# A change to a kernel

A Trainium2 kernel in raw Bass. Each change is traced through the code before it is run; then its result is given, and at the end why.

## The inputs

From the reference program:

~~~python
kernel_name = 'mk_adaln_d1_jaxref_r4_2ade34'
~~~

The reference program's inputs, by name, type and shape:

~~~text
L0_attn_x: float32 [2, 2048, 256]
L0_attn_qkv_w: float32 [768, 256]
L0_attn_out_w: float32 [256, 256]
L0_attn_hex_w: float32 [6, 256]
L0_attn_hamming_lambda_logit: float32 []
L0_attn_q6_w: float32 [6, 256]
L0_attn_transforms: float32 [7, 6, 6]
L0_attn_transform_weights: float32 [16, 7]
L0_attn_scale_logit: float32 []
L0_attn_sips_alpha: float32 [1]
L0_attn_sips_beta: float32 [1]
L0_ffn_rw1: float32 [256, 1024]
L0_ffn_rb1: float32 [1024]
L0_ffn_rw2: float32 [1024, 8]
L0_ffn_rb2: float32 [8]
L0_ffn_w1: float32 [8, 256, 1024]
L0_ffn_b1: float32 [8, 1024]
L0_ffn_w2: float32 [8, 1024, 256]
L0_ffn_b2: float32 [8, 256]
L0_c: float32 [2, 256]
L0_wmod: float32 [256, 1536]
~~~

## The kernel

This version passes the check below. Parts that the changes do not touch are left out, as marked.

~~~python
from contextlib import ExitStack
import concourse.bass as bass
from concourse import mybir
ACT = mybir.ActivationFunctionType
ALU = mybir.AluOpType
F32 = mybir.dt.float32
F32R = mybir.dt.float32r
U32 = mybir.dt.uint32
AX_X = mybir.AxisListType.X
ds = bass.ds
P = 128
B, T, D, H, HD, NT, HEX = 2, 2048, 256, 16, 16, 7, 6
NTOK = B * T
HID, E, TOPK = 1024, 8, 2
KC = D // P
BLK = 512
TPB = BLK // P
NBLK = T // BLK
NTILE = NTOK // P
HG = 4
NG = H // HG
NIT = B * NG
ROWS = 64
HROWS = 2 * HEX
BIAS_ROWS = 4 * HROWS + 2
VW = 32
# ... lines 27 to 31 left out
VOID = E * REGION
# ... lines 33 to 35 left out
N_RBLK = B * NBLK
LOW_EARLY, LOW_LATE = (0, 3, 1, 2, 4), (5, 6, 7)
assert TPB == 4
N_BLK = B * NBLK
BLOCKS = [(i // NBLK, i % NBLK) for i in range(N_BLK)]
ITERS = [(i, g) for i in range(N_BLK) for g in range(NG)]
def block_steps(qb):
    k = TPB * qb
    late = lambda j, column: (k + j, column, j * P, BLK - j * P)
    return [[(kt, 0, 0, BLK)] for kt in range(k)] + [
        [late(0, 0)], [late(3, 0), late(1, P)], [late(2, 2 * P)]]
STEPS = [(it, pieces) for it, (i, _) in enumerate(ITERS) for pieces in block_steps(BLOCKS[i][1])]
NSTEP = len(STEPS)
FIRST = [min(s for s, (n, _) in enumerate(STEPS) if n == it) for it in range(len(ITERS))]
LAST = [max(s for s, (n, _) in enumerate(STEPS) if n == it) for it in range(len(ITERS))]
DIAG = [s for it in range(len(ITERS)) for s in range(LAST[it] - 2, LAST[it] + 1)]
MASKS_BEFORE = {s: n for n, s in enumerate(DIAG)}
PE_LEAD = 3
DVE_LEAD = 2
NBUF = 4
PARTS = ["T0", "T1", "C", "Q0", "L", "Q1", "Q2", "V0", "Q3", "V1", "G"]
EARLY = 2
START = {i: FIRST[i * NG] for i in range(N_BLK)}
HEAD_PARTS = [(0, o) for o in PARTS] + [(1, o) for o in PARTS[:-1]]
PIECES = [(o, half) for o in PARTS for half in ((None,) if o in ("T0", "T1", "L") else (0, 1))]
LAST_CLOSE = FIRST[(N_BLK - 1) * NG - 1] - 7
CLOSES = {i: min(FIRST[i * NG - 1] - 7, LAST_CLOSE * (i - 1) // (N_BLK - EARLY)) for i in range(EARLY, N_BLK)}
OPENS = {i: CLOSES.get(i - 1, 1) for i in range(EARLY, N_BLK)}
SLOT = {0: [(1, "G", None)]}
OUTS = range(N_BLK - 1)
OUT_PIECES = [("P0", 0), ("P0", 1), ("P1", 0), ("P1", 1)]
NORM_PARTS = 5
EARLY_OUT, LANDING = 14, 6
taken = 0
for i in range(EARLY, N_BLK):
    for n, (o, half) in enumerate(PIECES):
        even = OPENS[i] + n * (CLOSES[i] - OPENS[i]) // len(PIECES)
        step = taken + (CLOSES[i] - OPENS[i] > len(PIECES)) if half == 1 else max(even, taken + 1)
        SLOT.setdefault(step, []).append((i, o, half))
        taken = step
NEAR_KEYS = {LAST[it] - PE_LEAD + d for it in range(len(ITERS)) for d in range(-1, 3)}
DEN_AT, RECIP_AT, INV_AT, OUT_LOAD_AT, SHARE_AT, STATS_AT, SEED_AT, X1_AT, LN_AT, H2_AT = ({} for _ in range(10))
inverted = loadable = 0
def clear_of(step, taken):
    while step in taken:
        step += 1
    return step
# ... lines 83 to 90 stand in the diff
    step = load + LANDING + (3 if i else 7)
    for n in range(2):
        while step in SLOT or step + 1 in SLOT:
            step += 1
        SLOT[step], SLOT[step + 1] = [(i, f"P{n}", 0)], [(i, f"P{n}", 1)]
        STATS_AT[step + 4] = (i, n)
        step += 2
    SEED_AT[step + 4], X1_AT[step + 3] = i, i
    step += 5
    for part in range(NORM_PARTS):
        step = clear_of(step, DIAG)
        LN_AT[step] = (i, part)
        step += 1
    H2_AT[step + 2] = i
    loadable = step + 4
DONE_AT = {s: [(i, o) for i, o, half in SLOT[s] if half != 0] for s in SLOT}
PART_ORDER = HEAD_PARTS + [part for s in sorted(SLOT) for part in DONE_AT[s]]
PART_NUMBER = {part: n for n, part in enumerate(PART_ORDER)}
EMPTIED = {part: sum(o != "C" for _, o in PART_ORDER[:n + 1]) for n, part in enumerate(PART_ORDER)}
POOL_LAG = 3
FILL_AT = {}
for s in range(NSTEP):
    if s not in SLOT:
        last = max(n for n in SLOT if n < s)
        i, o, half = SLOT[last][-1]
        assert half != 0
        FILL_AT[s] = (i, o)
NORM_AT = {}
# ... lines 119 to 125 stand in the diff
URGENT = {"gate": 1, "share": 1, "norm": 1, "ln": 2, "split": 3}
PIECE_OF = {"C": "codes", "L": "lattice", "G": "guard"}
POOL_JOBS, JOB_DONE = {}, {}
pending = []
for s in range(NSTEP):
    fresh = []
    for i, o in DONE_AT.get(s - POOL_LAG, []):
        if o in PIECE_OF:
            fresh += [(PIECE_OF[o], i, n) for n in range(len(COST[PIECE_OF[o]]))]
        elif o[0] == "Q":
            fresh.append(("heads", i, int(o[1])))
    fresh += [("norm", i, t) for i, t in NORM_AT.get(s, [])]
    if s in SHARE_AT:
        fresh += [("share", SHARE_AT[s], k) for k in range(KC)]
        if SHARE_AT[s] % NBLK == 0:
            fresh.insert(0, ("gate", SHARE_AT[s], 0))
    if s in LN_AT:
        fresh.append(("ln",) + LN_AT[s])
    if s == ROWS_FREE + 4:
        fresh += [("split", 0, n) for n in range(4)]
    pending = sorted(pending + fresh, key=lambda job: URGENT.get(job[0], 0))
    room = 1.9 if s in DIAG else 3.4
    while pending:
        kind, i, n = pending[0]
        cost = COST[kind][n % len(COST[kind])]
        short = BLOCKS[ITERS[STEPS[s][0]][0]][1] == 0
        if cost > room and (s in POOL_JOBS or s in DIAG and cost > 2.4 and not short):
            break
        POOL_JOBS.setdefault(s, []).append(pending.pop(0))
        JOB_DONE[kind, i, n] = s
        room -= cost
assert not pending
LAST_JOB = {"C": ("codes", 3), "L": ("lattice", 1), "G": ("guard", 0)}
STORE_AT = {}
for s in DONE_AT:
    for i, o in DONE_AT[s]:
        if o == "V1":
            STORE_AT.setdefault(s + POOL_LAG + 1, []).append((i, o))
        elif o in LAST_JOB or o[0] == "Q":
            kind, n = LAST_JOB.get(o, ("heads", int(o[1]) if o[0] == "Q" else 0))
            if (kind, i, n) in JOB_DONE:
                STORE_AT.setdefault(JOB_DONE[kind, i, n] + 1 + (i > EARLY), []).append((i, o))
H2_AT = {JOB_DONE["ln", i, NORM_PARTS - 1] + 1: i for i in OUTS}
LAST_SPLIT = JOB_DONE["split", 0, 3]
BACK_AT = {max(LAST_SPLIT + 2, max(s for s, i in H2_AT.items() if i == N_BLK - 3) + 2): (0, N_BLK - 2),
# ... lines 171 to 188 stand in the diff
    return min(column for _, column, _, _ in STEPS[step][1])
def build(nc, a, out):
    dram = {}
    def scratch(name, shape, dt=F32):
        dram[name] = nc.dram_tensor(name, shape, dt, kind="Internal").ap()
    scratch("q_split", (B * H * 2 * HD, T))
    scratch("k_split", (B * H * 2 * HD, T))
    scratch("lat_split", (B * H * 4 * HEX, T))
    scratch("soft_split", (B * 4 * HEX, T))
    scratch("code_split", (B * 2 * 4 * HEX, T))
    scratch("guard_split", (B * H * 2, T))
    scratch("v_rows", (B * T, H * VW))
    scratch("o_t", (NIT * P, T))
    scratch("inv_rows", (B * H, T))
    scratch("h2_rows", (NTOK, D))
    scratch("x_rows", (VOID + P, PAY))
    with ExitStack() as ctx:
        sb = lambda scope, n, shape, dt=F32: scope.enter_context(nc.sbuf_tensor(n, shape, dt))
# ... lines 207 to 221 left out
        with ExitStack() as c1:
# ... lines 223 to 227 left out
            with ExitStack() as c2:
# ... lines 229 to 237 left out
                stage_front(nc, a, dram, modrow, ident, scal, shift, rstd, lattice, rows_sb, front, wo, den, ln,
                            rw1_hi, rw1_lo, x1_stored, h2_back, out)
            stage_router(nc, a, dram, modrow, ident, rows_sb, w2_raw, w2_split, w2_in, out, wo, den, ln, rw1_hi, rw1_lo,
                         tile_expert, expert_f, tile_row, x1_stored, h2_back)
        stage_experts(nc, a, dram, modrow, ident, rows_sb, tile_expert, expert_f, tile_row, w2_raw, w2_split, w2_in, w2_low,
                      out)
HAM, SCALE, ALPHA, BETA, SIG_HAM, SIG_SCALE, HALF_LAM, LAT_SCALE, INV_BETA, ROOM = range(10)
def borrowed(rows_sb):
# ... lines 246 to 255 left out
    v_st = borrow(TPB * H * VW).rearrange("p (t h v) -> p t h v", t=TPB, h=H)
    return wqkv, wcode, x_blk, xn, h, h_t, v_st
def stage_modulation(nc, a, modrow, ident, scal, shift, rstd, lattice, rows_sb, front):
    with ExitStack() as ctx:
        sb = lambda n, s, dt=F32: ctx.enter_context(nc.sbuf_tensor(n, s, dt))
        sem = lambda n: ctx.enter_context(nc.semaphore(n))
# ... lines 262 to 287 left out
        def _(sp):
# ... lines 289 to 300 left out
            for i in range(EARLY):
                row = BLOCKS[i][0] * T + BLOCKS[i][1] * BLK
                sp.dma_start(x_blk[:, i, :, :], a["x"][row:row + BLK, :].rearrange("(t p) d -> p t d", p=P)
# ... lines 304 to 310 left out
        def _(act):
# ... lines 312 to 321 left out
            for b in range(B):
                cols = slice((b * 6 + 2) * D, (b * 6 + 4) * D)
# ... lines 324 to 336 left out
        def _(dve):
            done = [0]
            def then_wait(ins):
                done[0] += 1
                ins.then_inc(chain, 1)
                dve.wait_ge(chain, done[0])
# ... lines 343 to 370 left out
            for t in range(NT):
                dst = lat3 if t == 0 else lat_term[:, :, :]
                then_wait(dve.tensor_tensor(dst, trans[:, t:t + 1, :].broadcast_to([HEX, H, HEX]),
# ... lines 374 to 391 left out
            for b in range(B):
                for part in range(6):
                    cols = slice((b * 6 + part) * D, (b * 6 + part + 1) * D)
# ... lines 395 to 398 left out
def output_views(dram, i):
    b, c = BLOCKS[i]
    cols = slice(c * BLK, (c + 1) * BLK)
    o = dram["o_t"].rearrange("(z h v) t -> z h v t", h=H, v=VW)
    inv = dram["inv_rows"].rearrange("(z h) t -> z h t", h=H)
    spread = lambda ap: ap.rearrange("z h (s u) -> (z h) s u", u=H * BLK // P)
    sums = [o[b:b + 1, k * H // KC:(k + 1) * H // KC, 0:HD, cols].rearrange("z h v t -> (z h) v t") for k in range(KC)]
    wide = [inv[b:b + 1, k * H // KC:(k + 1) * H // KC, cols].rearrange("z h (o t) -> (z h) o t", o=1
                                                                       ).broadcast_to([H // KC, HD, BLK])
            for k in range(KC)]
    return sums, spread(o[b:b + 1, :, HD, cols]), spread(inv[b:b + 1, :, cols]), wide
# ... lines 410 to 423 left out
def stage_front(nc, a, dram, modrow, ident, scal, shift, rstd, lattice, rows_sb, front, wo, den, ln,
                rw1_hi, rw1_lo, x1_stored, h2_back, out):
    with ExitStack() as ctx:
        sb = lambda n, s, dt=F32: ctx.enter_context(nc.sbuf_tensor(n, s, dt))
        ps = lambda n, s: ctx.enter_context(nc.psum_tensor(n, s, F32))
        sem = lambda n: ctx.enter_context(nc.semaphore(n))
        right = lambda n, s, dt=F32: ctx.enter_context(nc.sbuf_tensor(n, s, dt, side="right"))
        k_st = right("k_st", [P, 2, HG // 2, T], F32R)
        probs = right("probs", [P, NBUF, HG, BLK])
        work = right("work", [P, KC * HID], F32)
        q_mv = sb("q_mv", [P, 2, HG // 2, BLK], F32R)
        w_st = sb("w_st", [P, SLOTS_W, BLK], F32R)
        u_mv = sb("u_mv", [P, 2, HG // 2, BLK], F32R)
        v_sb = sb("v_sb", [P, 2, T // P, HG * VW])
# ... lines 438 to 453 left out
        g_hi = sb("g_hi", [H, BLK], F32R)
        g_lo = sb("g_lo", [H, BLK], F32R)
        x_o = sb("x_o", [P, TPB, D])
        num = qk_hi[:, 2:4, :].bitcast(F32)
        inv_w = qk_lo[:, 2:4, :].bitcast(F32)
        h2 = inv_w.rearrange("p k (z d) -> p (k z) d", d=D)
        raw_ps = ps("raw_ps", [P, HG, BLK])
        bil_ps = ps("bil_ps", [P, 2, BLK])
        o_ps = ps("o_ps", [P, BLK])
        part_ps = ps("part_ps", [P, BLK])
        pad_ready, ones_ready = sem("pad_ready"), sem("ones_ready")
        h_ready, part_mm, emptied, code_ready, hi_ready = (
            sem("h_ready"), sem("part_mm"), sem("emptied"), sem("code_ready"), sem("hi_ready"))
        w_ready, s_ready, code_used, soft_abs_ready, lo_ready, lat_ready, lat_abs_ready, g_ready = (
            sem("w_ready"), sem("s_ready"), sem("code_used"), sem("soft_abs_ready"), sem("lo_ready"),
            sem("lat_ready"), sem("lat_abs_ready"), sem("g_ready"))
        first_hi, first_lat = sem("first_hi"), sem("first_lat")
# ... lines 471 to 477 stand in the diff
        raw_mm, bil_mm, pv_mm = sem("raw_mm"), sem("bil_mm"), sem("pv_mm")
        tanh_ready, sum_ready, exp_ready, mask_ready = (
            sem("tanh_ready"), sem("sum_ready"), sem("exp_ready2"), sem("mask_ready"))
        o_ready = sem("o_ready")
        gate_done, wo_in, wo_ready, den_in, inv_ready, inv_stored, o_back, x_o_in = (
            sem("gate_done"), sem("wo_in"), sem("wo_ready"), sem("den_in"), sem("inv_ready"), sem("inv_stored"),
            sem("o_back"), sem("x_o_in"))
        share_ready, stats_ready, seed_ready, h2_ready, h2_stored = (
            sem("share_ready"), sem("stats_ready"), sem("seed_ready"), sem("h2_ready"), sem("h2_stored"))
        rw_in, rw1_split = sem("rw_in"), sem("rw1_split")
        o_stored = [sem(f"o_stored{p}") for p in range(2)]
        block = ctx.enter_context(nc.Block())
        N_QK, N_W, N_S, N_L, N_G, N_V = 2, 4, 4, 4, 2, 1
        N_KEYS, N_BIAS, N_CODES = 10, 6, 2
        N_EARLY = 5
        early_banks = [part_ps[:, :]] + [raw_ps[:, hd, :] for hd in range(HG)]
        def bank_of(part):
# ... lines 495 to 507 left out
        def part_rows(name, sides, parts, n, side, part, b, c):
            view = dram[name].rearrange("(z h q r) t -> z h q r t", h=sides, q=parts, r=n)
            return view[b:b + 1, side, part, :, c * BLK:(c + 1) * BLK].rearrange("z h r t -> (z h) r t")
        def store_heads(eng, i, m):
            b, c = BLOCKS[i]
            at = m if i < EARLY else m % 2
            for part, src in enumerate((qk_hi, qk_lo)):
                eng.dma_start(part_rows("q_split" if m < 2 else "k_split", H, 2, HD,
                                        slice((m % 2) * 8, (m % 2) * 8 + 8), part, b, c),
                              src[:, at, :].bitcast(F32)).then_inc(st_qk[m], 16)
        def normalise(eng, then_wait, i, t):
            b, c = BLOCKS[i]
            tile = b * (NBLK * TPB) + c * TPB + t
# ... lines 521 to 531 left out
        def _(sp):
            def load_rows(i):
                b, c = BLOCKS[i]
                if i >= 2:
                    sp.wait_ge(h_ready, TPB * (i - 1))
                row = b * T + c * BLK
                sp.dma_start(x_blk[:, i % 2, :, :], a["x"][row:row + BLK, :].rearrange("(t p) d -> p t d", p=P)
                             ).then_inc(x_in[i % 2], 16)
            def store(i, o):
                b, c = BLOCKS[i]
                if o == "C":
                    sp.wait_ge(w_ready, i + 1)
                    for part in range(4):
                        sp.dma_start(part_rows("code_split", 2, 4, HEX, slice(0, 2), part, b, c),
                                     (w_hi, w_lo, w_lo, w_hi)[part][:, :].bitcast(F32)).then_inc(st_w, 16)
                    sp.wait_ge(s_ready, i + 1)
                    for part in range(4):
                        sp.dma_start(part_rows("soft_split", 1, 4, HEX, slice(0, 1), part, b, c),
                                     (s_hi, s_lo)[part % 2][HEX:HROWS, :].bitcast(F32)).then_inc(st_s, 16)
                elif o[0] == "Q":
                    m = int(o[1])
                    if i < EARLY:
                        sp.wait_ge(emptied, EMPTIED[i, o])
                    else:
                        sp.wait_ge(lo_ready, 4 * (i - EARLY) + m + 1)
                    store_heads(sp, i, m)
                elif o == "L":
                    sp.wait_ge(lat_ready, i + 1)
                    for part in range(4):
                        sp.dma_start(part_rows("lat_split", H, 4, HEX, slice(0, H), part, b, c),
                                     (l_hi, l_lo)[part % 2][:, :].bitcast(F32)).then_inc(st_l, 16)
                elif o == "V1":
                    sp.wait_ge(emptied, EMPTIED[i, "V1"])
                    row = b * T + c * BLK
                    sp.dma_start(dram["v_rows"][row:row + BLK, :].rearrange("(n p) v -> p n v", p=P),
                                 v_st[:, :, :, :].rearrange("p t h v -> p t (h v)")).then_inc(st_v, 16)
                elif o == "G":
                    sp.wait_ge(g_ready, i + 1)
                    for part, src in enumerate((g_hi, g_lo)):
                        dst = part_rows("guard_split", H, 2, 1, slice(0, H), part, b, c)
                        sp.dma_start(dst.rearrange("h r t -> (h r) t"), src[:, :].bitcast(F32)).then_inc(st_g, 16)
            def heads(name, n, i, g, cols):
                row = (BLOCKS[i][0] * H + g * HG) * n
                return dram[name][row:row + HG * n, cols]
# ... lines 576 to 597 stand in the diff
                p, n = it % 2, 4 * HEX
                own = slice(c * BLK, (c + 1) * BLK)
                if it >= 2:
                    sp.wait_ge(bil_mm, HG * (LAST[it - 2] + 1))
                sp.wait_ge(st_l, 16 * N_L * (i + 1))
                sp.wait_ge(st_s, 16 * N_S * (i + 1))
                sp.wait_ge(st_g, 16 * N_G * (i + 1))
                lat = heads("lat_split", n, i, g, own).rearrange("(j z r) t -> z r j t", z=2, r=n)
                gd = heads("guard_split", 2, i, g, own).rearrange("(j z r) t -> z r j t", z=2, r=2)
                sf = dram["soft_split"][b * n:(b + 1) * n, own].rearrange("r (o t) -> r o t", o=1)
                load = lambda dst, src: sp.dma_start(dst.bitcast(F32), src).then_inc(bias_in[p], 16)
                for z in range(2):
                    row = z * ROWS
                    load(u_mv[row:row + n, p, :, :], lat[z])
                    load(u_mv[row + n:row + 2 * n, p, :, :], sf.broadcast_to([n, HG // 2, BLK]))
                    load(u_mv[row + 2 * n:row + BIAS_ROWS, p, :, :], gd[z])
# ... lines 614 to 625 stand in the diff
                n = 2 * 4 * HEX
                if i:
                    sp.wait_ge(codes_in, 16 * N_CODES * i)
                if i >= SLOTS_W:
                    sp.wait_ge(bil_mm, HG * (LAST[NBLK * NG - 1] + 1))
                sp.wait_ge(st_w, 16 * N_W * (i + 1))
                for z in range(2):
                    sp.dma_start(w_st[z * ROWS:z * ROWS + n, i % SLOTS_W, :].bitcast(F32),
                                 dram["code_split"][b * n:(b + 1) * n, c * BLK:(c + 1) * BLK]).then_inc(codes_in, 16)
            def store_out(it):
                i, g = ITERS[it]
                b, c = BLOCKS[i]
                row = (b * NG + g) * P
                sp.wait_ge(o_ready, it + 1)
                sp.dma_start(dram["o_t"][row:row + P, c * BLK:(c + 1) * BLK], o_sb[:, it % 2, :]
                             ).then_inc(o_stored[it % 2], 16)
            def load_den(i):
                for p in range(2):
# ... lines 644 to 646 left out
                sp.dma_start(den[:, 0, :], output_views(dram, i)[1]).then_inc(den_in, 16)
# ... lines 648 to 651 left out
            def store_inverse(i):
                sp.wait_ge(inv_ready, i + 1)
                sp.dma_start(output_views(dram, i)[2], den[:, 1, :]).then_inc(inv_stored, 16)
            def load_output(i):
                sums, _, _, wide = output_views(dram, i)
# ... lines 657 to 660 left out
                else:
                    sp.wait_ge(gate_done, 1)
                    for m in range(4):
                        sp.wait_ge(st_qk[m], 16 * N_QK * EARLY)
# ... lines 665 to 675 left out
            def store_h2(i):
                sp.wait_ge(h2_ready, i + 1)
                sp.dma_start(dram["h2_rows"][i * BLK:(i + 1) * BLK, :].rearrange("(t p) d -> p t d", p=P), h2[:, :, :]
                             ).then_inc(h2_stored, 16)
            def load_router_weights():
                last = N_BLK - 1
                multiplied(sp, last, "G")
                sp.wait_ge(emptied, EMPTIED[last, "G"])
                sp.wait_ge(g_ready, N_BLK)
                for stored, n in ((st_v, N_V), (st_w, N_W), (st_s, N_S), (st_l, N_L)):
                    sp.wait_ge(stored, 16 * n * N_BLK)
                sp.dma_start(rows_sb[:, 0:KC * HID].rearrange("p (k n) -> p k n", k=KC),
                             a["rw1"].rearrange("(k p) n -> p k n", p=P)).then_inc(rw_in, 16)
            def load_rows_back(first, end):
                sp.wait_ge(rw1_split, 4)
                sp.wait_ge(h2_stored, 16 * end)
                sp.dma_start(rows_sb[:, first * TPB * PAY:end * TPB * PAY].rearrange("p (n d) -> p n d", d=PAY)[:, :, 0:D],
                             dram["h2_rows"][first * BLK:end * BLK, :].rearrange("(n p) d -> p n d", p=P)
                             ).then_inc(h2_back, 16)
# ... lines 695 to 700 stand in the diff
            store(0, "G")
            load_bias(0)
# ... lines 703 to 718 stand in the diff
                    for o in ("Q0", "Q1", "Q2", "Q3", "C", "L", "V1"):
                        store(1, o)
                for i, o in STORE_AT.get(s, []):
                    store(i, o)
                if s in ROWS_AT:
                    load_rows(ROWS_AT[s])
                if s == ROWS_FREE:
                    load_router_weights()
                if s - 1 in LAST:
                    store_out(LAST.index(s - 1))
                if s in DEN_AT:
                    load_den(DEN_AT[s])
                if s in INV_AT:
                    store_inverse(INV_AT[s])
                if s in OUT_LOAD_AT:
                    if OUT_LOAD_AT[s] % NBLK == 0:
                        load_gate_weights(OUT_LOAD_AT[s])
# ... lines 736 to 742 left out
            store_out(len(ITERS) - 1)
            for s in o_stored:
                sp.wait_ge(s, 16 * len(ITERS) // 2)
        @block.gpsimd
        def _(pool):
            done = [0]
            def then_wait(ins):
                done[0] += 1
                ins.then_inc(pool_chain, 1)
                pool.wait_ge(pool_chain, done[0])
# ... lines 753 to 790 left out
            def split_heads(i, m):
                pool.wait_ge(emptied, EMPTIED[i, f"Q{m}"])
                if m >= 2:
                    pool.wait_ge(st_qk[m - 2], 16 * N_QK * (i + 1))
                elif i > EARLY:
                    pool.wait_ge(st_qk[m + 2], 16 * N_QK * i)
                else:
                    pool.wait_ge(st_qk[m], 16 * N_QK * i)
# ... lines 799 to 801 left out
                pool.wait_ge(lo_ready, 4 * (i - EARLY) + m + 1)
# ... lines 803 to 810 left out
            def mask(s):
                pool.wait_ge(exp_ready, s + 1)
                for _, column, _, _ in STEPS[s][1]:
                    tri = probs[:, s % NBUF, :, column:column + P]
                    ins = pool.affine_select(out=tri, in_=tri, compare_op=ALU.is_ge, fill=0.0, base=0,
                                             pattern=[[0, HG], [1, P]], channel_multiplier=-1)
                ins.then_inc(mask_ready, 1)
            def gate_weights(i):
                b = BLOCKS[i][0]
# ... lines 820 to 830 left out
            def second_norm(i, part):
                b = BLOCKS[i][0]
# ... lines 833 to 849 left out
            def split_router_weights(n):
                cols = slice(n // 2 * HID, (n // 2 + 1) * HID)
# ... lines 852 to 858 left out
            def piece(kind, i, n):
# ... lines 860 to 863 left out
                elif kind == "heads":
# ... lines 865 to 890 left out
            pool.memset(v_st[:, :, :, HD:VW], 1.0).then_inc(ones_ready, 1)
            pool.memset(w_st[:, :, :].bitcast(F32), 1.0).then_inc(pad_ready, 1)
            for i in range(EARLY):
                low_codes(i)
                low_lattice(i)
            whole("norm", EARLY)
            for s in range(NSTEP):
                if s in MASKS_BEFORE:
                    mask(s)
                for kind, i, n in POOL_JOBS.get(s, []):
                    piece(kind, i, n)
        @block.tensor
        def _(pe):
            def project(i, o, half=None):
                bank = bank_of((i, o))
                halves = (0, 1) if half is None else (half,)
                if half != 1:
                    emptied_before(pe, (i, o))
                if o[0] == "T":
# ... lines 910 to 932 left out
                elif o[0] == "P":
                    pe.wait_ge(wo_ready, BLOCKS[i][0] + 1)
# ... lines 935 to 940 left out
                elif o == "G":
                    if 0 in halves:
                        pe.wait_ge(lat_abs_ready, i + 1)
                        mm = pe.matmul(bank[0:H, :], head_sum[:, :], lat_abs[:, :], start=True, stop=False)
                    if 1 in halves:
                        pe.wait_ge(soft_abs_ready, i + 1)
                        mm = pe.matmul(bank[0:H, :], soft_sum[:, :], soft_abs[:, :], start=False, stop=True)
                if half != 0:
                    mm.then_inc(part_mm, 1)
            def keep_clock(part):
                i, o = part
                if o == "C":
                    pe.matmul(part_ps[ROWS:P, :], ident[:, ROWS:P], modrow[:, 0:BLK], start=True, stop=True)
                else:
                    pe.wait_ge(emptied, EMPTIED[i, o])
                    pe.matmul(part_ps[:, :], ident[:, :], modrow[:, 0:BLK], start=True, stop=True)
            def raw_scores(s):
# ... lines 958 to 971 stand in the diff
                it, pieces = STEPS[s]
                i, _ = ITERS[it]
                p, b = it % 2, BLOCKS[i][0]
                codes = lambda kt: w_st[:, (b * NBLK + kt // TPB) % SLOTS_W, kt % TPB * P:(kt % TPB + 1) * P]
                if s == FIRST[it]:
                    pe.wait_ge(bias_in[p], 16 * N_BIAS * (it // 2 + 1))
                    pe.wait_ge(codes_in, 16 * N_CODES * (i + 1))
                for hd in pair:
                    row = hd % 2 * ROWS
                    if HG * s + hd >= 2:
                        pe.wait_ge(sum_ready, HG * s + hd - 1)
                    for kt, column, query, width in pieces:
                        mm = pe.matmul(bil_ps[:, hd % 2, column:column + width],
                                       codes(kt)[row:row + BIAS_ROWS, :],
                                       u_mv[row:row + BIAS_ROWS, p, hd // 2, query:query + width],
                                       start=True, stop=True)
                    mm.then_inc(bil_mm, 1)
            def weighted_values(s):
                it, pieces = STEPS[s]
                p = it % 2
                if s in MASKS_BEFORE:
                    pe.wait_ge(mask_ready, MASKS_BEFORE[s] + 1)
                else:
                    pe.wait_ge(exp_ready, s + 1)
                if s == FIRST[it]:
                    pe.wait_ge(values_in[it % 4], 16 * (it // 4 + 1))
                    if it:
                        pe.wait_ge(o_ready, it)
# ... lines 1000 to 1006 stand in the diff
            pe.wait_ge(p_in, 64)
            for i, o in HEAD_PARTS:
                project(i, o)
            pe.wait_ge(emptied, EMPTIED[HEAD_PARTS[-1]])
            for s in range(PE_LEAD):
                raw_scores(s)
                if s:
                    bilinear(s - 1, (2, 3))
                bilinear(s, (0, 1))
            for s in range(NSTEP):
                if s + PE_LEAD < NSTEP:
                    raw_scores(s + PE_LEAD)
                if s + PE_LEAD - 1 < NSTEP:
                    bilinear(s + PE_LEAD - 1, (2,))
                weighted_values(s)
                if s + PE_LEAD - 1 < NSTEP:
                    bilinear(s + PE_LEAD - 1, (3,))
                if s + PE_LEAD < NSTEP:
                    bilinear(s + PE_LEAD, (0,))
                for i, o, half in SLOT.get(s, []):
                    project(i, o, half)
                if s in FILL_AT:
                    keep_clock(FILL_AT[s])
                if s + PE_LEAD < NSTEP:
                    bilinear(s + PE_LEAD, (1,))
        @block.scalar
        def _(act):
# ... lines 1034 to 1039 left out
            def high_half(i, m):
                multiplied(act, i, f"Q{m}")
                if i:
                    act.wait_ge(st_qk[m], 16 * N_QK * i)
                act.activation(qk_hi[:, m, :], bank_of((i, f"Q{m}")), ACT.Copy,
                               scale=scal[:, INV_BETA:INV_BETA + 1] if m < 2 else 1.0).then_inc(hi_ready, 1)
            def tanh(s):
                first = first_column(s)
                act.wait_ge(raw_mm, s + 1)
                if s >= NBUF:
                    act.wait_ge(pv_mm, s + 1 - NBUF)
                act.activation(probs[:, s % NBUF, :, first:BLK], raw_ps[:, :, first:BLK], ACT.Tanh
                               ).then_inc(tanh_ready, 1)
            def exp(s):
                first = first_column(s)
                act.wait_ge(sum_ready, HG * (s + 1))
                scores = probs[:, s % NBUF, :, first:BLK]
# ... lines 1057 to 1076 left out
            for i in range(EARLY):
# ... lines 1078 to 1089 left out
            for s in range(NSTEP):
# ... lines 1091 to 1093 left out
                for i, o in DONE_AT.get(s - 2, []):
# ... lines 1095 to 1097 left out
        def _(dve):
            done = [0]
            def then_wait(ins):
                done[0] += 1
                ins.then_inc(dve_chain, 1)
                dve.wait_ge(dve_chain, done[0])
            def empty(i, o):
                bank = bank_of((i, o))
                multiplied(dve, i, o)
                if o[0] == "T":
                    ins = dve.tensor_copy(h_t[:, int(o[1]), :], bank)
                elif o[0] == "Q" and i < EARLY:
# ... lines 1110 to 1114 left out
                elif o[0] == "Q":
                    m = int(o[1])
                    if 4 * (i - EARLY) + m >= 1:
                        dve.wait_ge(lo_ready, 4 * (i - EARLY) + m)
# ... lines 1119 to 1129 left out
                elif o[0] == "V":
# ... lines 1131 to 1133 left out
                    ins = dve.tensor_copy(v_st[:, 2 * n:2 * n + 2, :, 0:HD],
# ... lines 1135 to 1140 left out
                elif o == "G":
                    if i:
                        dve.wait_ge(g_ready, i)
                    if i >= EARLY:
                        dve.wait_ge(lo_ready, 4 * (i - EARLY) + 4)
# ... lines 1146 to 1148 left out
            def score_sum(s, hd):
                first = first_column(s)
                if hd == 0:
                    dve.wait_ge(tanh_ready, s + 1)
                dve.wait_ge(bil_mm, HG * s + hd + 1)
                scores = probs[:, s % NBUF, hd, first:BLK]
                dve.scalar_tensor_tensor(scores, scores, scal[:, ALPHA:ALPHA + 1], bil_ps[:, hd % 2, first:BLK],
                                         ALU.mult, ALU.add).then_inc(sum_ready, 1)
            def evacuate(it):
                dve.wait_ge(pv_mm, LAST[it] + 1)
# ... lines 1159 to 1197 left out
            for s in range(DVE_LEAD):
                for hd in range(HG):
                    score_sum(s, hd)
            for s in range(NSTEP):
                for hd in range(HG):
                    if hd == HG // 2:
                        for i, o in DONE_AT.get(s - 1, []):
                            if o != "C":
                                empty(i, o)
                    if s + DVE_LEAD < NSTEP:
                        score_sum(s + DVE_LEAD, hd)
                if s in LAST:
                    evacuate(LAST.index(s))
                if s == GATES_AT:
                    finish_gates()
                if s in RECIP_AT:
                    invert(RECIP_AT[s])
# ... lines 1215 to 1227 left out
def stage_router(nc, a, dram, modrow, ident, rows_sb, w2_raw, w2_split, w2_in, out, wo, den, ln, rw1_hi, rw1_lo,
                 tile_expert, expert_f, tile_row, x1_stored, h2_back):
    with ExitStack() as ctx:
        sb = lambda n, s, dt=F32: ctx.enter_context(nc.sbuf_tensor(n, s, dt))
        ps = lambda n, s: ctx.enter_context(nc.psum_tensor(n, s, F32))
        sem = lambda n: ctx.enter_context(nc.semaphore(n))
        HC = HID // P
        SLOTS = TPB * TOPK
        LAST_B = N_RBLK - 1
        right = lambda n, s, dt=F32: ctx.enter_context(nc.sbuf_tensor(n, s, dt, side="right"))
# ... lines 1238 to 1250 left out
        before = sb("before", [P, P])
# ... lines 1252 to 1268 left out
        seen = sb("seen", [P, TPB + 1, E])
        row = sb("r_row", [P, TPB, E])
        picked = sb("r_picked", [P, TPB, TOPK, E])
        place_f = sb("place_f", [P, SLOTS])
        place = sb("place", [P, NTILE * TOPK], U32)
# ... lines 1274 to 1312 left out
        def _(sp):
            sums, den_view, inv_view, wide = output_views(dram, LAST_B)
            own = slice(LAST_B * BLK, (LAST_B + 1) * BLK)
            sp.dma_start(den[:, 0, :], den_view).then_inc(den_in, 16)
            sp.dma_start(block_rows(LAST_B)[:, :, 0:D], a["x"][own, :].rearrange("(t p) d -> p t d", p=P)
# ... lines 1318 to 1327 left out
            sp.dma_start(before[:, :], a["before"]).then_inc(rw_in, 16)
# ... lines 1329 to 1339 left out
            sp.dma_start(out[own, :].rearrange("(t p) d -> p t d", p=P), block_rows(LAST_B)[:, :, 0:D]
                         ).then_inc(x1_stored, 16)
            sp.wait_ge(blank_ready, 2)
            sp.dma_start(dram["x_rows"][VOID:VOID + P, :], blank[:, :]).then_inc(blank_stored, 16)
            sp.dma_start(out[NTOK:NTOK + P, :], blank[:, 0:D]).then_inc(blank_stored, 16)
            sp.wait_ge(pads_ready, 1)
            for e in range(E):
                row = sp.value_load(pad_row[0:1, e:e + 1], min_val=0, max_val=VOID)
                sp.dma_start(dram["x_rows"][ds(row, P), :], blank[:, :]).then_inc(pads_stored, 16)
            sp.wait_ge(x1_stored, 16 * N_BLK)
# ... lines 1350 to 1352 left out
        def _(pe):
            def transpose_rows(n):
                if n == LAST_B:
                    pe.wait_ge(h2_last, 1)
                else:
                    pe.wait_ge(h2_back, 16 if n < N_BLK - 2 else 32)
# ... lines 1359 to 1384 left out
            def rank(n):
# ... lines 1386 to 1392 left out
                pe.matmul(rank_ps[:, 0:TPB * E], before[:, :], flat(both[:, :, :]), start=True, stop=False)
                pe.matmul(rank_ps[:, 0:TPB * E], all_ones[:, :], flat(seen[:, 0:TPB, :]),
# ... lines 1395 to 1438 left out
            pe.matmul(rank_ps[:, TPB * E:TPB * E + E], all_ones[:, :], seen[:, TPB, :], start=True, stop=True
# ... lines 1440 to 1479 left out
        def _(pool):
            done = [0]
            def then_wait(ins):
                done[0] += 1
                ins.then_inc(pool_chain, 1)
                pool.wait_ge(pool_chain, done[0])
            def scatter(n):
# ... lines 1487 to 1489 left out
                else:
                    pool.wait_ge(h2_back, 16 if n < N_BLK - 2 else 32)
                for t in range(TPB):
                    for s in range(TOPK):
                        tile = n * TPB + t
                        j = tile * TOPK + s
                        pool.indirect_dma_start(dram["x_rows"],
                                                bass.IndirectOffsetOnAxis(ap=place[:, j:j + 1], axis=0),
                                                rows_sb[:, tile * PAY:(tile + 1) * PAY], None).then_inc(scattered, 16)
            pool.memset(rw2[:, :, :], 0.0).then_inc(rw2_zeroed, 1)
            b = BLOCKS[LAST_B][0]
# ... lines 1501 to 1517 left out
            pool.wait_ge(x1_stored, 16 * N_BLK)
# ... lines 1519 to 1523 left out
        def _(dve):
            done = [0]
            def then_wait(ins):
                done[0] += 1
                ins.then_inc(chain, 1)
                dve.wait_ge(chain, done[0])
# ... lines 1530 to 1557 left out
            def place_rows(n):
                dve.wait_ge(rank_mm, n + 1)
                dve.tensor_tensor(row[:, :, :], rank_ps[:, 0:TPB * E].rearrange("p (t e) -> p t e", e=E),
# ... lines 1561 to 1563 left out
                for s in range(TOPK):
                    dve.tensor_tensor(picked[:, :, s, :], hot[:, :, s, :], row[:, :, :], ALU.mult
# ... lines 1566 to 1574 left out
                else:
                    dve.wait_ge(h2_back, 16 if n < N_BLK - 2 else 32)
# ... lines 1577 to 1581 left out
                dve.tensor_copy(place[:, n * SLOTS:(n + 1) * SLOTS], place_f[:, :]).then_inc(place_ready, 1)
            def choose(n):
# ... lines 1584 to 1608 left out
                dve.tensor_copy(seen[:, 0, :], seen[:, TPB, :]).then_inc(rank_step, 1)
                dve.wait_ge(rank_step, n * N_RANK + 3)
                dve.tensor_tensor(both[:, :, :], hot[:, :, 0, :], hot[:, :, 1, :], ALU.add).then_inc(rank_step, 1)
                for t in range(TPB):
                    dve.wait_ge(rank_step, n * N_RANK + (4 + t))
                    dve.tensor_tensor(seen[:, t + 1, :], seen[:, t, :], both[:, t, :], ALU.add
                                      ).then_inc(rank_step, 1)
            for m in range(N_RBLK + LAG):
                if m < N_RBLK:
                    split_rows(m)
                if m == 0:
                    invert()
                    dve.memset(seen[:, :, :], 0.0).then_inc(seen_ready, 1)
# ... lines 1622 to 1676 left out
def stage_experts(nc, a, dram, modrow, ident, rows_sb, tile_expert, expert_f, tile_row, w2_raw, w2_split, w2_in, w2_low,
                  out):
    with ExitStack() as ctx:
        sb = lambda n, s, dt=F32: ctx.enter_context(nc.sbuf_tensor(n, s, dt))
        ps = lambda n, s: ctx.enter_context(nc.psum_tensor(n, s, F32))
        sem = lambda n: ctx.enter_context(nc.semaphore(n))
# ... lines 1683 to 1723 left out
        def _(sp):
            def step(m, u, active):
                if active(0):
# ... lines 1727 to 1729 left out
                    row = sp.value_load(tile_row[0:1, ds(m, 1)], min_val=0, max_val=VOID)
                    sp.dma_start(rows[:, u % 2, :], dram["x_rows"][ds(row, P), :]).then_inc(rows_in[u % 2], 16)
                    e = sp.value_load(tile_expert[0:1, ds(m, 1)], min_val=0, max_val=E - 1)
                    src = a["w1"].rearrange("e (k p) n -> e p k n", p=P)[ds(e, 1), :, :, :]
                    sp.dma_start(w1[:, u % WB, :, :], src.rearrange("z p k n -> (z p) k n")
                                 ).then_inc(w1_in[u % WB], 16)
            skewed(sp, NET, 0, UNROLL, step)
# ... lines 1737 to 1753 left out
        def _(pe):
# ... lines 1755 to 1758 left out
            def step(m, u, active):
# ... lines 1760 to 1796 left out
            skewed(pe, NET, 2, UNROLL, step)
        @block.scalar
        def _(act):
# ... lines 1800 to 1804 left out
            def step(m, u, active):
                if active(1):
# ... lines 1807 to 1810 left out
                    for hc in range(HC):
                        cols = slice(hc * P, (hc + 1) * P)
# ... lines 1813 to 1818 left out
            skewed(act, NET, 1, 2, step)
        @block.vector
        def _(dve):
# ... lines 1822 to 1832 left out
            def step(m, u, active):
                if active(2):
                    n, p = m - 2, (u - 2) % 2
                    for half in range(2):
                        cols = ds(half * HALF, HALF)
                        dve.wait_ge(hid_raw_ready, n * 2 + (half + 1 + HR_0))
                        dve.wait_ge((fc2_half, fc2_mm)[half], n + 2)
                        dve.tensor_copy(hid_hi[:, cols], hid_raw[:, p, cols]).then_inc(hid_hi_ready, 1)
                        dve.wait_ge(hid_hi_ready, n * 2 + (half + 1))
                        dve.tensor_tensor(hid_lo[:, cols], hid_raw[:, p, cols], hid_hi[:, cols].bitcast(F32),
                                          ALU.subtract).then_inc(hid_lo_ready, 1)
                if active(0):
# ... lines 1845 to 1853 left out
                    dve.tensor_scalar(late[:, k:k + 1], col(TOKEN), float(T), None, ALU.is_ge)
# ... lines 1855 to 1875 left out
            skewed(dve, NET, 2, TR, step)
INPUTS = ["x", "c_t", "wmod", "ident", "scalars", "transforms", "transform_weights", "qkv_wt", "code_wt",
          "head_sum", "soft_sum", "out_wt", "rw1", "rw2", "rb1_cols", "rb2", "before", "ones", "iota",
          "region_base", "pad_base", "token_rows",
          "w1", "w2", "b1_cols", "b2"]
def kernel(**inputs):
# ... lines 1882 to 1888 left out
    given = {
        "x": flat(arr("attn_x").reshape(NTOK, D)),
        "c_t": flat(arr("c").T),
# ... lines 1892 to 1895 left out
        "qkv_wt": flat(arr("attn_qkv_w").T),
        "code_wt": flat(np.concatenate([arr("attn_q6_w"), arr("attn_hex_w")]).T),
        "out_wt": flat(arr("attn_out_w").T),
        "rw1": flat(arr("ffn_rw1")),
        "rw2": flat(arr("ffn_rw2")),
        "rb1_cols": flat(arr("ffn_rb1").reshape(HID // P, P).T),
# ... lines 1902 to 1904 left out
        "b1_cols": flat(arr("ffn_b1").reshape(E * HID // P, P).T),
# ... lines 1906 to 1909 left out
        "before": np.triu(np.ones((P, P), np.float32), 1),
# ... lines 1911 to 1922 left out
    return r.results[0]["out"][:NTOK].reshape(B, T, D)
~~~

## The check

Each version is built for the chip and then run in the instruction-level simulator with its race detector on. The run must end, and the outputs must be finite and agree with the reference within bounds. A version can fail by a data race, a semaphore race, a deadlock, NaN or inf, wrong values, a read of memory that it has not written, or a refusal by the build. The simulator fills memory that was never written with NaN and refuses most reads of bytes that still belong to an earlier tile.

## Change 1, to the kernel above

~~~diff
--- before.py
+++ after.py
@@ -83,8 +83,9 @@
 for i in OUTS:
     last = LAST[i * NG + NG - 1]
     a = max(last + (EARLY_OUT if i == 0 else 5), inverted + 1)
-    DEN_AT[a], RECIP_AT[a + 4] = i, i
-    inverted = a + 6
+    turn = 4 if i == 0 else 10
+    DEN_AT[a], RECIP_AT[a + turn] = i, i
+    inverted = a + turn + 2
     INV_AT[inverted] = i
     load = clear_of(max(inverted + 2, loadable + 3), NEAR_KEYS)
     OUT_LOAD_AT[load], SHARE_AT[load + LANDING] = i, i
@@ -119,7 +120,8 @@
 for i in range(EARLY + 1, N_BLK):
     for t in range(TPB):
         NORM_AT.setdefault(OPENS[i] - 9 + 2 * t, []).append((i, t))
-ROWS_AT = {OPENS[i - 2] + 2 if i > EARLY + 2 else 3: i for i in range(EARLY + 2, N_BLK)}
+ROWS_AT = {12: EARLY + 1, 16: EARLY + 2}
+ROWS_AT.update({OPENS[i - 2] + 2: i for i in range(EARLY + 3, N_BLK)})
 ROWS_FREE = CLOSES[N_BLK - 1] + POOL_LAG + 4
 COST = {"codes": (1.9, 2.2, 1.3, 3.2), "lattice": (3.2, 1.9), "heads": (1.9,), "guard": (3.4,), "norm": (2.0,) * TPB,
         "gate": (1.3,), "share": (1.25,) * KC, "ln": (2.3, 2.9, 2.2, 2.4, 2.4), "split": (1.0, 2.3) * 2}
@@ -171,18 +173,34 @@
            max(H2_AT) + 2: (N_BLK - 2, N_BLK - 1)}
 SLOTS_W = 5
 GATES_AT = 9
-KEYS_AT = {max(LAST[it - 2] - PE_LEAD, 0): it for it in range(2, len(ITERS))}
+QUERIES_AT = {max(LAST[it - 2] - PE_LEAD, 0): it for it in range(2, len(ITERS))}
+N_SETS = 6
+def home(it):
+    i, g = ITERS[it]
+    return NBLK // 2 * (g // 2) if BLOCKS[i][1] < NBLK // 2 else 0
+def fresh(it):
+    i, g = ITERS[it]
+    c = BLOCKS[i][1]
+    return c if c < NBLK // 2 or c == NBLK // 2 and g < 2 else 0
+def read_places(it):
+    return set((it % 2, home(it) + c) for c in range(BLOCKS[ITERS[it][0]][1] + 1))
+def written_places(it):
+    return set((it % 2, home(it) + c) for c in range(fresh(it), BLOCKS[ITERS[it][0]][1] + 1))
+PLACE_FREE = {it: max([before for before in range(it) if read_places(before) & written_places(it)], default=-1)
+              for it in range(len(ITERS))}
+KEYS_AT = {}
+for it in range(2, len(ITERS)):
+    i, g = ITERS[it]
+    step = max(LAST[it - 2] - PE_LEAD, 0)
+    if i >= NBLK and BLOCKS[i][1] < NBLK // 2:
+        stored = max(s for s in STORE_AT if (i, "Q3") in STORE_AT[s])
+        ahead = LAST[PLACE_FREE[it]] + (3 if it % 2 else 1) + 3 * (g // 2) + 3 * BLOCKS[i][1]
+        step = min(step, max(ahead, stored + 3, LAST[it - N_SETS] - PE_LEAD + 1))
+    KEYS_AT.setdefault(step, []).append(it)
 BIAS_AT = {LAST[it - 2] - PE_LEAD + 1: it for it in range(2, len(ITERS))}
-def values_row(it):
-    i, g = ITERS[it]
-    return T // P // 2 * (g // 2) if BLOCKS[i][1] < NBLK // 2 else 0
-def values_used(it):
-    return set((it % 2, row) for row in range(values_row(it), values_row(it) + (BLOCKS[ITERS[it][0]][1] + 1) * TPB))
-VALUES_FREE = {it: max([before for before in range(it) if values_used(before) & values_used(it)], default=-1)
-               for it in range(len(ITERS))}
 VALUES_AT = {}
 for it in range(2, len(ITERS)):
-    VALUES_AT.setdefault(max(LAST[VALUES_FREE[it]] + 1 if VALUES_FREE[it] >= 0 else 0, LAST[it - 3] + 1 if it > 2 else 0),
+    VALUES_AT.setdefault(max(LAST[PLACE_FREE[it]] + 1 if PLACE_FREE[it] >= 0 else 0, LAST[it - 3] + 1 if it > 2 else 0),
                          []).append(it)
 CODES_AT = {LAST[i * NG - 2] - PE_LEAD - 1: i for i in range(1, N_BLK)}
 def first_column(step):
@@ -471,7 +489,7 @@
         dve_chain, pool_chain = sem("dve_chain"), sem("pool_chain")
         st_qk = [sem(f"st_qk{m}") for m in range(4)]
         st_w, st_s, st_l, st_g, st_v = sem("st_w"), sem("st_s"), sem("st_l"), sem("st_g"), sem("st_v")
-        keys_in = [sem(f"keys_in{p}") for p in range(2)]
+        keys_in = [sem(f"keys_in{p}") for p in range(N_SETS)]
         bias_in = [sem(f"bias_in{p}") for p in range(2)]
         values_in = [sem(f"values_in{p}") for p in range(4)]
         codes_in = sem("codes_in")
@@ -576,22 +594,35 @@
             def load_keys(it):
                 i, g = ITERS[it]
                 c, p = BLOCKS[i][1], it % 2
+                done = max(PLACE_FREE[it], it - N_SETS)
+                if done >= 0:
+                    sp.wait_ge(raw_mm, LAST[done] + 1)
+                for m in (2, 3):
+                    sp.wait_ge(st_qk[m], 16 * N_QK * (i + 1))
+                new = slice(fresh(it) * BLK, (c + 1) * BLK)
+                place = slice((home(it) + fresh(it)) * BLK, (home(it) + c + 1) * BLK)
+                k_both = heads("k_split", 2 * HD, i, g, new).rearrange("(j z r) t -> z r j t", z=2, r=2 * HD)
+                k_rows = heads("k_split", 2 * HD, i, g, new).rearrange("(j z s r) t -> z s r j t", z=2, s=2, r=HD)
+                load = lambda dst, src: sp.dma_start(dst.bitcast(F32), src).then_inc(keys_in[it % N_SETS], 16)
+                for z in range(2):
+                    row = z * ROWS
+                    load(k_st[row:row + 2 * HD, p, :, place], k_both[z])
+                    load(k_st[row + 2 * HD:row + 3 * HD, p, :, place], k_rows[z, 1])
+                    load(k_st[row + 3 * HD:row + 4 * HD, p, :, place], k_rows[z, 0])
+            def load_queries(it):
+                i, g = ITERS[it]
+                c, p = BLOCKS[i][1], it % 2
                 if it >= 2:
                     sp.wait_ge(raw_mm, LAST[it - 2] + 1)
-                for m in range(4):
+                for m in (0, 1):
                     sp.wait_ge(st_qk[m], 16 * N_QK * (i + 1))
-                seen, own = slice(0, (c + 1) * BLK), slice(c * BLK, (c + 1) * BLK)
-                k_both = heads("k_split", 2 * HD, i, g, seen).rearrange("(j z r) t -> z r j t", z=2, r=2 * HD)
-                k_rows = heads("k_split", 2 * HD, i, g, seen).rearrange("(j z s r) t -> z s r j t", z=2, s=2, r=HD)
+                own = slice(c * BLK, (c + 1) * BLK)
                 q_rows = heads("q_split", 2 * HD, i, g, own).rearrange("(j z r) t -> z r j t", z=2, r=2 * HD)
-                load = lambda dst, src: sp.dma_start(dst.bitcast(F32), src).then_inc(keys_in[p], 16)
                 for z in range(2):
-                    row = z * ROWS
-                    load(k_st[row:row + 2 * HD, p, :, seen], k_both[z])
-                    load(k_st[row + 2 * HD:row + 3 * HD, p, :, seen], k_rows[z, 1])
-                    load(k_st[row + 3 * HD:row + 4 * HD, p, :, seen], k_rows[z, 0])
                     for half in range(2):
-                        load(q_mv[row + half * 2 * HD:row + (half + 1) * 2 * HD, p, :, :], q_rows[z])
+                        row = z * ROWS + half * 2 * HD
+                        sp.dma_start(q_mv[row:row + 2 * HD, p, :, :].bitcast(F32), q_rows[z]
+                                     ).then_inc(keys_in[it % N_SETS], 16)
             def load_bias(it):
                 i, g = ITERS[it]
                 b, c = BLOCKS[i]
@@ -614,12 +645,12 @@
             def load_values(it):
                 i, g = ITERS[it]
                 b, c = BLOCKS[i]
-                if VALUES_FREE[it] >= 0:
-                    sp.wait_ge(pv_mm, LAST[VALUES_FREE[it]] + 1)
+                if PLACE_FREE[it] >= 0:
+                    sp.wait_ge(pv_mm, LAST[PLACE_FREE[it]] + 1)
                 sp.wait_ge(st_v, 16 * N_V * (i + 1))
-                first = values_row(it)
-                sp.dma_start(v_sb[:, it % 2, first:first + (c + 1) * TPB, :],
-                             dram["v_rows"][b * T:b * T + (c + 1) * BLK, g * (HG * VW):(g + 1) * (HG * VW)
+                first, end = home(it) + fresh(it), home(it) + c + 1
+                sp.dma_start(v_sb[:, it % 2, first * TPB:end * TPB, :],
+                             dram["v_rows"][b * T + fresh(it) * BLK:b * T + (c + 1) * BLK, g * (HG * VW):(g + 1) * (HG * VW)
                                             ].rearrange("(n p) v -> p n v", p=P)).then_inc(values_in[it % 4], 16)
             def load_codes(i):
                 b, c = BLOCKS[i]
@@ -695,6 +726,7 @@
             for o in ("Q0", "Q1", "C", "L"):
                 store(0, o)
             load_keys(0)
+            load_queries(0)
             store(0, "V1")
             sp.wait_ge(pad_ready, 1)
             load_codes(0)
@@ -703,16 +735,18 @@
             load_values(0)
             load_rows(2)
             load_keys(1)
+            load_queries(1)
             load_bias(1)
             load_values(1)
-            load_rows(3)
             for s in range(NSTEP):
                 for it in VALUES_AT.get(s, []):
                     load_values(it)
                 if s in CODES_AT:
                     load_codes(CODES_AT[s])
-                if s in KEYS_AT:
-                    load_keys(KEYS_AT[s])
+                for it in KEYS_AT.get(s, []):
+                    load_keys(it)
+                if s in QUERIES_AT:
+                    load_queries(QUERIES_AT[s])
                 if s in BIAS_AT:
                     load_bias(BIAS_AT[s])
                 if s == 0:
@@ -958,14 +992,14 @@
                 it, pieces = STEPS[s]
                 p = it % 2
                 if s == FIRST[it]:
-                    pe.wait_ge(keys_in[p], 16 * N_KEYS * (it // 2 + 1))
+                    pe.wait_ge(keys_in[it % N_SETS], 16 * N_KEYS * (it // N_SETS + 1))
                 if s:
                     pe.wait_ge(tanh_ready, s)
                 for kt, column, query, width in pieces:
                     for hd in range(HG):
                         row = hd % 2 * ROWS
                         mm = pe.matmul(raw_ps[:, hd, column:column + width],
-                                       k_st[row:row + ROWS, p, hd // 2, kt * P:(kt + 1) * P],
+                                       k_st[row:row + ROWS, p, hd // 2, home(it) * BLK + kt * P:home(it) * BLK + (kt + 1) * P],
                                        q_mv[row:row + ROWS, p, hd // 2, query:query + width], start=True, stop=True)
                 mm.then_inc(raw_mm, 1)
             def bilinear(s, pair):
@@ -1000,7 +1034,7 @@
                 for kt, column, query, width in pieces:
                     for hd in range(HG):
                         mm = pe.matmul(o_ps[hd * VW:(hd + 1) * VW, query:query + width],
-                                       v_sb[:, p, values_row(it) + kt, hd * VW:(hd + 1) * VW],
+                                       v_sb[:, p, home(it) * TPB + kt, hd * VW:(hd + 1) * VW],
                                        probs[:, s % NBUF, hd, column:column + width],
                                        start=(s == FIRST[it]), stop=(s == LAST[it]))
                 mm.then_inc(pv_mm, 1)
~~~

### Trace

1. The hunks, in order.
- Output schedule: the reciprocal moves from 4 to 10 steps after `DEN_AT` for i>0, moving `RECIP_AT`, `INV_AT`, `OUT_LOAD_AT` and what derives from them.
- `ROWS_AT`: x block 3 loads at step 12, block 4 at 16.
- Schedule functions: `home`, `fresh`, `PLACE_FREE`, `N_SETS = 6`; `KEYS_AT` holds lists, `QUERIES_AT` is new, `VALUES_AT` uses `PLACE_FREE`.
- `keys_in`: six semaphores instead of two.
- `load_keys` is split into keys (`k_st`, new blocks only) and `load_queries` (`q_mv`).
- `load_values` writes only new blocks of `v_sb`.
- SP prologue and loop: new calls, `load_rows(3)` removed.
- PE: the wait on `keys_in[it % N_SETS]`, and `home` offsets into `k_st` and `v_sb`.

2. Base numbers. Steps per iteration are 3, 7, 11, 15 for c = 0..3, so `NSTEP` = 288. LAST is 2, 5, 8, 11, 18, 25, 32, 39, 50, 61, 72, 83, 98, 113, 128, 143 for its 0..15, then 146, 149, 152, 155, 162, and so on.

3. Does a reduced load leave a read place holding the wrong head group? For parity 0: it 0 writes place 0, it 2 (g=2) place 2, it 4 place 1 and reads 0,1, it 6 place 3 and reads 2,3. It 8 (c=2, g=0) writes place 2 and reads 0..2; places 0 and 1 still hold g=0 blocks from its 0 and 4, since nothing wrote them in between. It 10 (g=2) has fresh 0 and rewrites 0..2. Its 12 and 14 rewrite 0..3. The second batch repeats with its 16, 18, 20, 22, 24. Parity 1 is the same. `k_st` is read at `home(it) * BLK + kt * P` and `v_sb` at `home(it) * TPB + kt`, which agree with the load slices; sources start at `fresh(it) * BLK`. Contents are right.

4. Can a key load overwrite a place still being read? The wait is `raw_mm >= LAST[done] + 1` with `done = max(PLACE_FREE[it], it - N_SETS)`. It 4: (0,1) has no earlier reader, so no wait is needed. It 8: `PLACE_FREE` = 6. It 16: 14. Its 18 and 20 write (0,2) and (0,1), whose last reader is 14; its 16 and 18 read other places. It 22: last reader 14, and the set rule raises done to 16. It 24: 22. Earlier writers of a place also read it, so they are covered, and PE matmuls complete in program order as the Trainium skill's TensorE page states. The tensor is interleaved by head pair, but the byte sets are disjoint.

5. `keys_in` counts. Keys make 3 DMAs per z, so 6; queries 2 per z, so 4; together 10 = `N_KEYS`. It 20 uses set 2 after its 2, 8, 14 and waits for 160*4 = 640. Could its increments satisfy it 14's wait for 480? `load_keys(20)` waits for raw 128 to be done, after PE passed that wait. Queries of it+6 wait for it+4. The same bound holds for all six sets, including it 6 waiting for it 0. The DMA page's warning about two transfers sharing one count does not bite, because only the full sum is used.

6. `q_mv`: `load_queries` keeps the `raw_mm` wait for LAST[it-2]+1 and the `st_qk` waits for m = 0, 1; keys wait for m = 2, 3. `store_heads` puts m<2 into `q_split` and the others into `k_split`, so each reader waits for its writer. Could block 5's stores fill block 4's count? `split_heads` waits `st_qk[m + 2], 16 * N_QK * i` for m < 2 and `st_qk[m - 2], 16 * N_QK * (i + 1)` for m >= 2 before refilling `qk_hi`, so block 4's store on a semaphore has landed before block 5's store on it.

7. Does `load_values` lose an ordering? It 4 now has `PLACE_FREE` = -1, so the `pv_mm` wait disappears while `values_in[0]` is reused. Can its increment meet it 0's wait for 16? `load_values(4)` is issued at step 6 (LAST[1]+1), after `store_out(0)` at step 3 on the same SP, which waits `o_ready >= 1`; that follows it 0's PV work through `evacuate`. In general LAST[it-3]+1 exceeds LAST[it-4]+1, so `store_out(it-4)` has been waited for. For it 20: step 150, with `store_out(16)` at 147. Sound. Bytes are covered by the `PLACE_FREE` wait where a reader exists.

8. Does SP block itself? Its 16..23 use the earlier issue. It 16: min(125, 129) = 125, waiting for raw 128, which PE issues at its step 125; `load_queries(16)` waits for the same there. It 18: about 132. It 20: block 5's Q3 finishes projecting near 129, is split and stored in the mid 130s, and the load comes 3 steps after the store. It 22: at least 144, waits for raw 146, issued by PE at step 143; keys and queries for 16 went at 125, bias at 126, values at 129. It 23: at least 152, waits for raw 149, with keys 17 at 140. Each awaited event needs only loads already issued. `max(s for ...)` has a `STORE_AT` entry, because `assert not pending` puts every heads job in `JOB_DONE`.

9. `load_rows`. Block 3 at step 12 waits `h_ready >= 8`; its normalisation is queued from pool step 17 (`OPENS[3]` = 26, less 9). Block 4 at 16 waits for 12, given by `whole("norm", EARLY)` in the pool prologue. Other keys are 28, 68, 107, with no collision. Order per `x_in` parity is still 2,4,6 and 3,5,7. The normalise waits themselves are left out.

10. Do the later outputs still fit? i=0 loads at 33, slots 46/47 and 51/52, loadable 70. i=1 at 73, i=2 at 108. i=3: a=148, inverse store 160, load 162, P slots 176/177 and 180/181, loadable 196. i=4: a=161, inverse store 173, load 199. i=5: inverse store 200, load 229. i=6: a=232, inverse store 244, load 259, P slots 268..271, seed 276, norm parts 277..281, rows back near 284. All stay below 288. P halves remain adjacent, so `assert half != 0` holds. Inverse store i always precedes load i, and den i+1 follows inverse store i. The waits inside `invert` and `load_output` are left out.

11. Legality and names. DMA ranks are unchanged, and partition starts for matmul inputs remain 0 or 64. The module list `fresh` is finished before the function takes that name. Four more semaphores and no more SBUF are used. Rows 0..63 and 64..127 of each place are filled by 32+16+16, so no matmul reads unwritten bytes.

12. Weighing. No fault follows from the printed lines. The riskiest access is the early key load into a place beside one being read, such as it 22 at step 144; `sp.wait_ge(raw_mm, LAST[done] + 1)` closes it, with it-6 included to protect the semaphore. A residual doubt is the shifted schedule meeting hidden waits. The forecast is a pass.

Verdict before the run: it passes the check (chance of passing: 80 in 100).

### Result

The version passed the check.

## Why change 1 passed

A near version failed with a semaphore race:

~~~text
SemaphoreRace: PE (I-6211) waits for semaphore $154 keys_in4 >= 480, which can be met by SP (I-990) (incremented it to 336), SP (I-991) (incremented it to 352), SP (I-992) (incremented it to 368), SP (I-993) (incremented it to 384), SP (I-994) (incremented it to 400), SP (I-995) (incremented it to 416), SP (I-999) (incremented it to 432), SP (I-1000) (incremented it to 448), SP (I-1001) (incremented it to 464), SP (I-1002) (incremented it to 480) and also by SP (I-999) (incremented it to 432), SP (I-1000) (incremented it to 448), SP (I-1001) (incremented it to 464), SP (I-1002) (incremented it to 480), SP (I-1049) (incremented it to 496), SP (I-1050) (incremented it to 512), SP (I-1051) (inc [cut]
~~~

From that version to this one:

~~~diff
--- before.py
+++ after.py
@@ -195,6 +195,6 @@
     if i >= NBLK and BLOCKS[i][1] < NBLK // 2:
         stored = max(s for s in STORE_AT if (i, "Q3") in STORE_AT[s])
-        ahead = LAST[PLACE_FREE[it]] + (3 if it % 2 else 1) + 3 * (g // 2) + 6 * BLOCKS[i][1]
-        step = min(step, max(ahead, stored + 3))
+        ahead = LAST[PLACE_FREE[it]] + (3 if it % 2 else 1) + 3 * (g // 2) + 3 * BLOCKS[i][1]
+        step = min(step, max(ahead, stored + 3, LAST[it - N_SETS] - PE_LEAD + 1))
     KEYS_AT.setdefault(step, []).append(it)
 BIAS_AT = {LAST[it - 2] - PE_LEAD + 1: it for it in range(2, len(ITERS))}
@@ -595,6 +595,7 @@
                 i, g = ITERS[it]
                 c, p = BLOCKS[i][1], it % 2
-                if PLACE_FREE[it] >= 0:
-                    sp.wait_ge(raw_mm, LAST[PLACE_FREE[it]] + 1)
+                done = max(PLACE_FREE[it], it - N_SETS)
+                if done >= 0:
+                    sp.wait_ge(raw_mm, LAST[done] + 1)
                 for m in (2, 3):
                     sp.wait_ge(st_qk[m], 16 * N_QK * (i + 1))
~~~

The place closest to breaking is the reuse of a `keys_in` semaphore six iterations later. With `N_SETS = 6`, its 4, 10, 16 and 22 share `keys_in4`. The message's wait for 480 is it 16's (160 * 3). Increments 336 to 416 are its six key loads, and 432 to 480 its four query loads. I-1049 onward are most likely it 22's keys.

In the near version `load_keys(22)` waited, besides its `st_qk` waits, only on `PLACE_FREE[22]`, which is 14, so on `raw_mm >= 129`. PE's wait for it 16 stands in `raw_scores(144)`, which PE issues at its step 141, so nothing ordered it 22's increments after that wait. They could make up the 480 while it 16's own loads were still landing. The DMA page states this hazard for two transfers in flight on one semaphore.

Now `done = max(PLACE_FREE[it], it - N_SETS)` gives 16, and `sp.wait_ge(raw_mm, LAST[done] + 1)` asks for 147. `raw_mm` reaches that only after PE has passed its wait for it 16. The floor `LAST[it - N_SETS] - PE_LEAD + 1` moves the issue to step 144 or later, which keeps SP from stalling long at that wait. The place rule keeps `k_st` bytes safe; the semaphore needs its own rule.

On a chip. No chip run of this version is shown, and a pass in the simulator leaves that open.

The trace in hindsight. The forecast was right, and steps 4 and 5 decided it: "the set rule raises done to 16", and the check of the earlier wait on the same set. One reason in step 5 is false: the shared-count warning "does not bite, because only the full sum is used". The near version also waited for the full sum, 480, and raced; the page's own example is a full multiple too. What closes it is that the next load on the set starts after PE has passed the earlier wait.

The recounted steps, places and output slots agree. Step 7 leans on `evacuate`, partly left out; steps 9 and 10 say that waits in the normalisation, `invert` and `load_output` are left out. The pass settles those doubts for the simulator.

To carry over. When loads are issued further ahead and share a ring of semaphores, check that each load waits for the consumer of the previous load on its own semaphore, or for that previous load to have landed in full, separately from the wait that frees its buffer place.
